# A change to a kernel

A Trainium2 kernel in raw Bass. Each change is traced through the code before it is run; then its result is given, and at the end why.

## The inputs

The reference program's inputs, by name, type and shape:

~~~text
L0_attn_x: float32 [4, 2048, 512]
L0_attn_W_in: float32 [2048, 512]
L0_attn_conv_w: float32 [1024, 1, 4]
L0_attn_conv_b: float32 [1024]
L0_attn_W_B: float32 [64, 1024]
L0_attn_W_C: float32 [1024, 64]
L0_attn_D_param: float32 [1024]
L0_attn_W_out: float32 [512, 1024]
L0_attn_ln_gamma: float32 [512]
L0_attn_ln_beta: float32 [512]
L0_ffn_gate_w: float32 [8, 512]
L0_ffn_ln_gamma: float32 [512]
L0_ffn_ln_beta: float32 [512]
L0_ffn_fc1s: float32 [8, 2048, 512]
L0_ffn_b1s: float32 [8, 2048]
L0_ffn_fc2s: float32 [8, 512, 2048]
L0_ffn_b2s: float32 [8, 512]
~~~

## The kernel

This version passes the check below. Parts that the changes do not touch are left out, as marked.

~~~python
from contextlib import ExitStack
import concourse.bass as bass
from concourse import mybir
from concourse.alu_op_type import AluOpType as ALU
F32 = mybir.dt.float32
F32R = mybir.dt.float32r
BF16 = mybir.dt.bfloat16
U32 = mybir.dt.uint32
ACT = mybir.ActivationFunctionType
AX = mybir.AxisListType
RADD = bass.bass_isa.ReduceOp.add
P = 128
N, D, C, S, E, F = 8192, 512, 1024, 64, 8, 2048
SEQ = 2048
TB = 512
NB = N // TB
BPS = SEQ // TB
J = TB // P
NT = N // P
KD = D // P
NC_ = C // P
NW = 2 * NC_
FT = F // P
CAP = N // E
XW = D + E
EPS = 1e-5
# ... lines 27 to 33 stand in the diff
        self.nc, self.stack, self.counts = nc, stack, []
    def count(self, name, start=1):
        c = self.stack.enter_context(self.nc.semaphore(name))
        self.counts.append((c, start))
# ... lines 38 to 45 stand in the diff
        self.nc, self.stack, self.counts = nc, stack, counts
        self.count, self.tick = counts.count, counts.tick
        self.ends_at = {}
    def sb(self, name, shape, dt=F32):
        tile = self.stack.enter_context(self.nc.sbuf_tensor(name, shape, dt))
        self.ends_at[name] = self.nc.sbuf_base
        return tile
# ... lines 53 to 56 left out
class RowEnds:
    def __init__(self, m, t, banks):
# ... lines 59 to 65 left out
        self.gamma = m.sb("ln_g", [P, D])
# ... lines 67 to 72 left out
        self.row_scale = m.sb("row_scale", [P, NT])
        self.row_shift = m.sb("row_shift", [P, NT])
# ... lines 75 to 91 left out
        self.d_tick = m.tick("m_dtick")
    def load_x(self, sp, b, j, first_turn=False):
# ... lines 94 to 96 left out
    def store(self, sp, b, j):
        sp.wait_ge(self.c_fin, b * J + j + 1 + 1)
        sp.dma_start(self.out[b, j], self.res[j][:, :]).then_inc(self.c_st[j], 16)
    def twice_scale(self, pool, b):
        pool.wait_ge(self.c_s, b * J + 1)
        pool.sem_inc(self.p_tick, 1)
        pool.tensor_copy(self.twice[:, :], self.row_scale[:, bass.ds(b * J, J)]).then_inc(self.c_tw, 1)
        pool.wait_ge(self.c_tw, 2 * b + 1 + 1)
        pool.sem_inc(self.p_tick, 1)
        pool.tensor_scalar(self.twice[:, :], self.twice[:, :], 1.0, None, ALU.add).then_inc(self.c_tw, 1)
    def normal_rows(self, act, b, j):
        act.wait_ge(self.c_xt[j], 16 * (b + 1) + 1)
        act.wait_ge(self.c_po, b * J + 1)
        here = bass.ds(b * J + j, 1)
        act.activation(self.xn_rows[j][:, :], self.x_rows[j][:, :], ACT.Identity, bias=self.row_shift[:, here],
                       scale=self.row_scale[:, here]).then_inc(self.c_nr, 1)
    def sum_rows(self, act, b, j):
        act.wait_ge(self.c_nr, b * J + j + 1 + 1)
        act.wait_ge(self.c_tw, 2 * b + 2 + 1)
        here = bass.ds(b * J + j, 1)
        act.activation(self.x_rows[j][:, :], self.x_rows[j][:, :], ACT.Identity, bias=self.row_shift[:, here],
                       scale=self.twice[:, j:j + 1]).then_inc(self.c_s, 1)
    def add_beta(self, pool, b, j):
        pool.wait_ge(self.c_s, b * J + j + 1 + 1)
        pool.tensor_tensor(self.x_rows[j][:, :], self.x_rows[j][:, :], self.beta[:, :],
                           ALU.add).then_inc(self.c_sb, 1)
    def inverse_std(self, pool, b):
# ... lines 124 to 126 left out
        pool.sem_inc(self.p_tick, 1)
        pool.tensor_scalar(self.std[:, :], self.mv[:, :, 1], EPS, None, ALU.add).then_inc(self.c_eps, 1)
        pool.wait_ge(self.c_eps, b + 1 + 1)
        pool.tensor_tensor(self.rstd[:, :], self.std[:, :], self.half[:, :], ALU.pow).then_inc(self.c_rs, 1)
    def take(self, dve, b, j):
# ... lines 132 to 134 left out
        dve.tensor_tensor(self.res[j][:, :], self.po[j][:, :], self.xn_rows[j][:, :],
                          ALU.add).then_inc(self.c_po, 1)
    def statistics(self, dve, b, j):
# ... lines 138 to 144 left out
        dve.sem_inc(self.d_tick, 1)
        dve.bn_aggr(self.mv[:, j, :], self.stats[:, j, :]).then_inc(self.c_mv, 1)
    def scale(self, dve, b, j):
# ... lines 148 to 150 left out
        dve.scalar_tensor_tensor(out=self.res[j][:, :], in0=self.res[j][:, :], scalar=self.mv[:, j, 0:1],
                                 in1=self.gamma[:, :], op0=ALU.subtract, op1=ALU.mult).then_inc(self.c_g, 1)
    def finish(self, dve, b, j):
        n = b * J + j
        dve.wait_ge(self.c_g, n + 1 + 1)
        dve.wait_ge(self.c_rs, b + 1 + 1)
        dve.wait_ge(self.c_sb, n + 1 + 1)
        dve.scalar_tensor_tensor(out=self.res[j][:, :], in0=self.res[j][:, :], scalar=self.rstd[:, j:j + 1],
# ... lines 159 to 164 stand in the diff
        self.c_row_end = m.count("g_nb")
        self.c_gate_t = m.count("g_t")
        self.c_scores = m.count("g_se")
# ... lines 168 to 171 left out
        self.c_th = m.count("m_th")
        self.c_tl = m.count("m_tl")
        self.c_t = m.count("m_t")
# ... lines 175 to 181 stand in the diff
        self.wc_hh = m.sb("wc_hh", [P, C], F32R)
        self.wc_lh = m.sb("wc_lh", [P, C], F32R)
        self.cw = m.sb("cw", [P, NC_, 4])
        self.cb = m.sb("cb", [P, NC_])
        self.dp = m.sb("dp", [P, NC_])
def stage_gate(mem, t, gates, ident, w, ends, ew, banks, sums):
    R = 4
    NG = NB // R
# ... lines 190 to 212 stand in the diff
    c_raw = ends.c_raw
    c_wh = m.count("g_wh")
    c_wl = sums.c_in_low
    c_gd = sums.c_gate_rows
    c_xs = sums.c_xt_store
    c_bn = m.count("g_bn")
# ... lines 219 to 230 left out
    c_sh = m.count("g_sh")
    c_sl = sums.c_small_low
    c_ta = sums.c_tanh
# ... lines 234 to 252 stand in the diff
        pe.wait_ge(c_sr, b + 1 + 1)
        pe.wait_ge(c_ta, b + 1)
        pe.sem_inc(t_tick, 1)
# ... lines 256 to 258 left out
        last.then_inc(c_sc, 1)
    def turn_tanh(act, b):
        act.wait_ge(c_sc, b + 1 + 1)
# ... lines 262 to 268 stand in the diff
        turn_scores(pe, NB - 1)
    def end_tanh(act):
        turn_tanh(act, NB - 1)
    def sync(sp):
        def load_raw(b, i, first=False):
            if not first:
                sp.wait_ge(c_wl, b - R + 1 + 1)
            sp.dma_start(w_raw[i][:, :], t["w_in"][:, bass.ds(b, 1), :].rearrange("p o d -> p (o d)")
                         ).then_inc(c_raw[i], 16)
        def load_x(b, i):
            sp.dma_start(xt[i][:, :, :], x_v[at(b)]).then_inc(c_x[i], 16)
        def store_xt(b, i):
            sp.wait_ge(c_tc, (b + 1) * KD + 1)
            sp.dma_start(xs_v[at(b)], xnt[i][:, :, :]).then_inc(c_xs[i], 16)
        def group(h, first=False, last=False):
            for i in range(R):
# ... lines 285 to 300 stand in the diff
        with sp.Fori(1, NG - 2) as h:
            group(h)
        sp.dma_start(staged2[0:S, 0:2, :], t["w_c"]).then_inc(c_win, 16)
# ... lines 304 to 306 left out
        sp.dma_start(w.cw[:, :, :], t["conv_w"]).then_inc(c_win, 16)
        sp.dma_start(w.cb[:, :], t["conv_b"]).then_inc(c_win, 16)
        sp.dma_start(w.dp[:, :], t["d_param"]).then_inc(c_win, 16)
# ... lines 310 to 316 stand in the diff
        pool.wait_ge(c_id, 0 + 1)
        pool.memset(ident[:, :], 0.0).then_inc(c_id, 1)
        pool.memset(half[:, :], -0.5).then_inc(c_id, 1)
        pool.wait_ge(c_id, 2 + 1)
        pool.affine_select(out=ident[:, :], in_=ident[:, :], compare_op=ALU.not_equal, fill=1.0,
                           base=0, pattern=[[-1, P]], channel_multiplier=1).then_inc(c_id, 1)
        def turn(b, i):
            here = bass.ds(at(b) * J, J)
            pool.wait_ge(c_mv, (b + 1) * J + 1)
            pool.wait_ge(c_rs, b + 1)
            if type(b) is not int or b >= 2:
                pool.wait_ge(c_xn, (b - 1) * J + 1)
            pool.sem_inc(p_tick, 1)
            pool.tensor_scalar(std[:, :], mv[i % 2][:, :, 1], EPS, None, ALU.add).then_inc(c_eps, 1)
# ... lines 331 to 333 left out
            pool.tensor_tensor(shift[i % 2][:, :], mv[i % 2][:, :, 0], rstd[i % 2][:, :],
                               ALU.mult).then_inc(c_nb, 1)
            pool.wait_ge(c_nb, 4 * b + 1 + 1)
            pool.sem_inc(p_tick, 1)
            pool.tensor_scalar(shift[i % 2][:, :], shift[i % 2][:, :], -1.0, None, ALU.mult).then_inc(c_nb, 1)
            pool.wait_ge(c_nb, 4 * b + 2 + 1)
            pool.sem_inc(p_tick, 1)
            pool.tensor_copy(ends.row_scale[:, here], rstd[i % 2][:, :]).then_inc(c_nb, 1)
            pool.tensor_copy(ends.row_shift[:, here], shift[i % 2][:, :]).then_inc(c_nb, 1)
        def w_low(b, i):
            tile = bass.ds(b, 1)
            pool.wait_ge(c_wh, b + 1 + 1)
            pool.sem_inc(p_tick, 1)
# ... lines 347 to 349 left out
        for i in range(R):
# ... lines 351 to 353 left out
        with pool.Fori(1, NG - 1) as h:
            for i in range(R):
                turn(h * R + i, i)
                w_low(h * R + i - 1, (i - 1) % R)
        for i in range(R):
            turn(NB - R + i, i)
            w_low(NB - R + i - 1, (i - 1) % R)
        w_low(NB - 1, R - 1)
# ... lines 362 to 367 left out
    def vector(dve):
        def statistics(b, h, i):
            dve.wait_ge(c_x[i], h * 16 + 16 + 1)
# ... lines 371 to 374 left out
            if type(b) is not int or b >= 2:
                dve.wait_ge(c_nb, (b - 1) * 4 + 1)
                dve.wait_ge(c_xn, (b - 1) * J + 1)
            dve.sem_inc(d_tick, 1)
            for j in range(J):
                dve.bn_aggr(mv[i % 2][:, j, :], stats[:, j, :]).then_inc(c_mv, 1)
        def normalise(b, i):
            dve.wait_ge(c_rs, b + 1 + 1)
            for j in range(J):
                dve.tensor_scalar(xt[i][:, j, :], xt[i][:, j, :], mv[i % 2][:, j, 0:1],
                                  rstd[i % 2][:, j:j + 1], ALU.subtract, ALU.mult).then_inc(c_xn, 1)
        def group(h, first=False, last=False):
            for i in range(R):
                b = h * R + i
                normalise(b, i)
                if first and i == 0:
                    statistics(1, 0, 1)
                if not (last and i >= R - 2):
                    statistics(b + 2, h + 1 if i >= R - 2 else h, (i + 2) % R)
                if not (first and i == 0):
                    gate_values(dve, b - 1)
        statistics(0, 0, 0)
        group(0, first=True)
# ... lines 398 to 400 left out
        dve.tensor_scalar(staged2[:, 3, :], staged2[:, 2, :], INPUT_FACTOR, None,
                          ALU.mult).then_inc(c_id, 1)
# ... lines 403 to 407 left out
    def tensor(pe):
        def group(h, first=False):
            for i in range(R):
                b = h * R + i
                pe.wait_ge(c_xn, (b + 1) * J + 1)
                for k in range(KD):
                    pe.wait_ge(c_tc, ((b - 1) * KD + k + 1 if not (first and i == 0) else 0) + 1)
# ... lines 415 to 418 left out
                if not (first and i == 0):
                    turn_scores(pe, b - 1)
                pe.wait_ge(c_sr, b + 1)
                for k in range(KD):
                    pe.wait_ge(c_tc, b * KD + k + 1 + 1)
                    pe.matmul(pst, gw[:, k, :], xnt[i][:, k, :], start=(k == 0),
                              stop=(k == KD - 1)).then_inc(c_se, 1)
        pe.wait_ge(c_id, 3 + 1)
        pe.wait_ge(c_gw, 16 + 1)
        group(0, first=True)
        with pe.Fori(1, NG) as h:
            group(h)
    def scalar(act):
        def w_high(b, h, i):
            act.wait_ge(c_raw[i], h * 16 + 16 + 1)
            tile = bass.ds(b, 1)
            act.copy(w_h[:, tile, :].rearrange("p o d -> p (o d)"), w_raw[i][:, :]).then_inc(c_wh, 1)
        def group(h, first=False, last=False):
            for i in range(R):
                b = h * R + i
                if last and i == R - 1:
                    w_high(b, h, i)
                if not first:
                    act.wait_ge(c_xs[i], h * 16 + 1)
                for k in range(KD):
                    act.wait_ge(c_t, b * KD + k + 1 + 1)
                    act.copy(xnt[i][:, k, :], pt[k][:, :]).then_inc(c_tc, 1)
                    if last and i == R - 1:
                        act.copy(ew.yt_h[0][:, k, :], pt[k][:, :]).then_inc(c_th, 1)
                if not (first and i == 0):
                    turn_tanh(act, b - 1)
                if not (last and i == R - 1):
# ... lines 451 to 454 left out
        group(0, first=True)
# ... lines 456 to 460 left out
        act.wait_ge(c_id, 4 + 1)
# ... lines 462 to 464 left out
class Experts:
    def __init__(self, m, t, ends):
# ... lines 467 to 474 left out
        self.gamma = m.sb("f_ln_g", [P, D])
# ... lines 476 to 496 left out
        self.p_tick, self.d_tick = ends.p_tick, ends.d_tick
# ... lines 498 to 500 left out
    def take_list(self, pool, g, i):
        pool.wait_ge(self.c_idx, 16 + 1)
        pool.sem_inc(self.p_tick, 1)
        pool.tensor_copy(self.idx_c[i][:, :], self.idx[:, bass.ds(g * J, J)]).then_inc(self.c_ix, 1)
    def gather(self, pool, g, j, i=0):
        pool.wait_ge(self.c_ix, g + 1 + 1)
        pool.wait_ge(self.c_kp, g + 1)
        pool.sem_inc(self.p_tick, 1)
        pool.indirect_dma_start(
            out=self.rows[:, j, 0:D], out_offset=None, in_=self.t["x"][:, :],
            in_offset=bass.IndirectOffsetOnAxis(ap=self.idx_c[i][:, j:j + 1], axis=0),
        ).then_inc(self.c_ga[j], 16)
    def gather_gates(self, pool, g, j, i=0):
        pool.wait_ge(self.c_mv, (g + 1) * J + 1)
        pool.sem_inc(self.p_tick, 1)
        pool.indirect_dma_start(
            out=self.rows[:, j, D:XW], out_offset=None, in_=self.t["gate_rows"][:, :],
            in_offset=bass.IndirectOffsetOnAxis(ap=self.idx_c[i][:, j:j + 1], axis=0),
        ).then_inc(self.c_ga[j], 16)
    def inverse_std(self, pool, g, half):
        for j in range(J):
# ... lines 522 to 524 left out
            pool.sem_inc(self.p_tick, 1)
            pool.tensor_scalar(self.std[:, j:j + 1], self.mv[:, j, 1:2], 1.0 + EPS, EPS * EPS, ALU.mult,
                               ALU.add).then_inc(self.c_eps, 1)
# ... lines 528 to 530 left out
    def statistics(self, dve, g, j):
# ... lines 532 to 537 left out
        dve.sem_inc(self.d_tick, 1)
        dve.bn_aggr(self.mv[:, j, :], self.stats[:, j, :]).then_inc(self.c_mv, 1)
    def normalise(self, dve, g, j):
# ... lines 541 to 545 left out
        dve.scalar_tensor_tensor(out=self.rows[:, j, 0:D], in0=self.rows[:, j, 0:D], scalar=self.mv[:, j, 0:1],
                                 in1=self.gamma[:, :], op0=ALU.subtract, op1=ALU.mult).then_inc(self.c_g, 1)
        dve.wait_ge(self.c_g, n + 1 + 1)
        dve.scalar_tensor_tensor(out=self.rows[:, j, 0:D], in0=self.rows[:, j, 0:D], scalar=self.rstd[:, j:j + 1],
                                 in1=self.beta[:, :], op0=ALU.mult, op1=ALU.add).then_inc(self.c_nm, 1)
# ... lines 551 to 566 left out
TQ = NT // (HOT_BLOCKS * len(HOT_AT))
LAST = NB - 1
assert HOT_BLOCK + HOT_BLOCKS == LAST
class Lists:
    def __init__(self, m, gates, thr, slots_d, ew, sums):
        EN = E * NT
        self.gates, self.thr, self.slots_d, self.ew = gates, thr, slots_d, ew
# ... lines 574 to 577 left out
        self.hi = m.sb("l_hi", [P, E, NT], BF16)
        self.lo = m.sb("l_lo", [P, E, NT], BF16)
# ... lines 580 to 584 left out
        self.before = m.sb("l_before", [P, P], BF16)
# ... lines 586 to 588 left out
        self.tile_no = m.sb("l_tile", [P, NT])
# ... lines 590 to 595 left out
        self.c_v = m.count("l_v")
# ... lines 597 to 607 left out
    def constants(self, pool, c_set, n):
# ... lines 609 to 615 left out
        pool.iota(self.tile_no[:, :], [[1, NT]], base=0, channel_multiplier=0,
# ... lines 617 to 621 left out
    def done(self, dve, ins):
        ins.then_inc(self.c_v, 1)
        self.v += 1
        dve.wait_ge(self.c_v, self.v + 1)
    def masks(self, dve):
        thr_b = self.thr[:, :].rearrange("p (e o) -> p e o", o=1).to_broadcast([P, E, NT])
# ... lines 628 to 630 left out
    def running(self, dve, pb, n, run):
        dve.wait_ge(self.c_pre, n + 1)
        for e in range(E):
            w = slice(e * NT, (e + 1) * NT)
            ins = dve.tensor_tensor_scan(run[:, w], self.one[:, 0:1].to_broadcast([P, NT]), pb[:, w], 0.0,
                                         ALU.mult, ALU.add)
            if e < E - 1:
                ins.then_inc(self.c_v, 1)
# ... lines 639 to 642 left out
    def plus_before(self, dve, pb, n, run):
        dve.wait_ge(self.c_pre, n + 1)
        dve.wait_ge(self.c_pu, n - 1 + 1)
        dve.tensor_tensor(run[:, :], run[:, :], pb[:, :], ALU.add).then_inc(self.c_pu, 1)
    def gt_running(self, dve, pb):
        self.running(dve, pb, 1, self.run_gt)
        self.done(dve, dve.tensor_copy(self.total[:, :],
                                       self.by_expert(self.run_gt[:, :])[:, :, NT - 1:NT].rearrange("p e o -> p (e o)")))
# ... lines 651 to 654 left out
    def add_total(self, dve):
        dve.wait_ge(self.c_pu, 4 + 1)
        total = self.total[:, :].rearrange("p (e o) -> p e o", o=1).to_broadcast([P, E, NT])
        self.done(dve, dve.tensor_tensor(self.by_expert(self.run_eq[:, :]), self.by_expert(self.run_eq[:, :]), total,
                                         ALU.add))
    def only_kept(self, dve, n, run, mask):
        dve.wait_ge(self.c_pu, n + 1)
        self.done(dve, dve.scalar_tensor_tensor(out=run[:, :], in0=run[:, :], scalar=NONE, in1=mask[:, :],
                                                op0=ALU.subtract, op1=ALU.mult))
    def slots(self, dve):
        self.done(dve, dve.scalar_tensor_tensor(out=self.run_gt[:, :], in0=self.run_gt[:, :], scalar=NONE,
                                                in1=self.run_eq[:, :], op0=ALU.add, op1=ALU.add))
# ... lines 667 to 691 left out
    def place(self, pe, pb, i, first, last):
        pe.wait_ge(self.c_hi1, i + 1 + 1)
        pe.wait_ge(self.c_til, (i + 1) * TQ + 1)
        for r in range(TQ):
            for g in range(2):
                ex = slice(g * EG, (g + 1) * EG)
                ins = pe.matmul(pb[:, g * 256:(g + 1) * 256], self.hi1[i % 2][:, r, ex, :].rearrange("p e l -> p (e l)"),
                                self.lov[i % 2][:, r, ex, :, :].rearrange("p e v l -> p (e v l)"),
                                start=first and r + g == 0,
                                stop=last and r == TQ - 1 and g == 1)
        ins.then_inc(self.c_q, 1)
    def gather_up(self, dve, pb, k):
# ... lines 704 to 707 left out
        else:
            dve.wait_ge(self.c_both, k + 1)
            dve.tensor_tensor(both, both, pb[:, :], ALU.add).then_inc(self.c_both, 1)
    def tokens(self, dve):
        dve.wait_ge(self.c_both, HOT_BLOCKS + 1)
        dve.wait_ge(self.c_til, NT + 1)
        for x in range(EG):
            q, w = slice(x * HI, (x + 1) * HI), x * 2 * LO
            dve.scalar_tensor_tensor(out=self.token_f[q, :, :], in0=self.both[q, :, w + LO:w + 2 * LO],
                                     scalar=float(P), in1=self.both[q, :, w:w + LO],
                                     op0=ALU.mult, op1=ALU.add).then_inc(self.c_v, 1)
            self.v += 1
        dve.wait_ge(self.c_v, self.v + 1)
# ... lines 721 to 728 left out
def stage_mixer(mem, t, gates, thr, ident, w, ends, ew, banks, sums, slots_d, gate_ends):
# ... lines 730 to 762 left out
    p_tick, d_tick = ends.p_tick, ends.d_tick
# ... lines 764 to 771 left out
    c_x = m.count("m_x")
    c_hi = m.count("m_hi")
    c_ho = sums.c_ho
    c_ev = m.count("m_ev")
    c_cv = sums.c_cv
# ... lines 777 to 792 left out
    c_ge = m.count("m_ge")
# ... lines 794 to 802 left out
    def sync(sp):
# ... lines 804 to 812 left out
        def turn(b):
            sp.wait_ge(c_tl, (b + 1) * KD + 1)
            load_rows(b + 1)
            for j in range(J):
                ends.store(sp, b - 1, j)
                ends.load_x(sp, b, j)
        def expert_tile(b, i):
            sp.wait_ge(c_ag, b * NW + i + 1 + 1)
            ew.load(sp, 0, i)
        def last_turn(b):
# ... lines 823 to 828 stand in the diff
            ends.load_x(sp, b, 0)
            expert_tile(b, 13)
            expert_tile(b, 14)
            ends.store(sp, b - 1, 1)
            ends.load_x(sp, b, 1)
            expert_tile(b, 15)
            ends.store(sp, b - 1, 2)
            ends.load_x(sp, b, 2)
            ends.store(sp, b - 1, 3)
# ... lines 838 to 848 left out
            store_wo(c)
            load_raw(4 + c)
        for c in range(4, NC_):
            store_wo(c)
        with sp.Fori(1, LAST) as b:
            turn(b)
        for dst, src in ((ew.gamma, t["f_ln_g"]), (ew.beta, t["f_ln_b"])):
            sp.dma_start(dst[:, :], src.to_broadcast([P, D])).then_inc(ew.c_small, 16)
        last_turn(LAST)
    def gpsimd(pool):
        pool.wait_ge(sums.c_gate_t, NB * KD + 1)
        pool.wait_ge(sums.c_scores, NB * KD + 1)
# ... lines 861 to 868 left out
        pool.tensor_scalar(cand[:, :], thr[:, :], step[:, 0:1], None, ALU.add).then_inc(c_cand, 1)
# ... lines 870 to 873 left out
        def halo_in(b, c, first_turn=False):
# ... lines 875 to 879 left out
            if not (first_turn and c < 2):
                pool.wait_ge(c_cv, TAPS * (n - 1) + 1)
                pool.wait_ge(c_ho, n - 1 + 1)
            pool.sem_inc(p_tick, 1)
            pool.tensor_copy(xin[c % 2][:, 0:3], halo[:, c, :]).then_inc(c_hi, 1)
        def halo_out(b, c):
            n = b * NC_ + c
            pool.wait_ge(c_x, n + 1 + 1)
            pool.wait_ge(c_hi, n + 1 + 1)
            pool.sem_inc(p_tick, 1)
            pool.tensor_copy(halo[:, c, :], xin[c % 2][:, TB:TB + 3]).then_inc(c_ho, 1)
        def new_sequence(b):
            pool.wait_ge(c_hi, NC_ * b + 1)
            pool.wait_ge(c_ho, NC_ * b + 1)
            pool.sem_inc(p_tick, 1)
            pool.tensor_copy(halo[:, :, :].rearrange("p c o -> p (c o)"), zeros[:, :]).then_inc(c_h0, 1)
        def load_wo(b, c):
            pool.wait_ge(c_ws, 16 * NC_ + 1)
            pool.wait_ge(c_o, b * NC_ + c - WO + 1 + 1)
            pool.sem_inc(p_tick, 1)
            pool.dma_start(wo[:, c % WO, :, :], wo_d[c]).then_inc(c_wo[c % WO], 16)
        def turn(b, last=False):
# ... lines 902 to 905 left out
            for c in range(NC_):
                halo_out(b, c)
                if c + 2 < NC_:
# ... lines 909 to 915 stand in the diff
            pool.wait_ge(c_ul, (b + 1) * NC_ + 1)
            ends.twice_scale(pool, b - 1)
            for j in range(J):
                ends.add_beta(pool, b - 1, j)
            ends.inverse_std(pool, b - 1)
            if last:
# ... lines 922 to 927 stand in the diff
        pool.wait_ge(c_h0, 1 + 1)
        halo_in(0, 0, True)
# ... lines 930 to 939 left out
        with pool.Fori(1, NB // BPS - 1) as q:
            new_sequence(q * BPS)
            pool.wait_ge(c_h0, q + 1 + 1)
            pool.sem_inc(p_tick, 1)
# ... lines 944 to 947 left out
        pool.sem_inc(p_tick, 1)
        with pool.Fori(NB - BPS, LAST) as b:
            turn(b)
        turn(LAST, last=True)
    def scalar(act):
# ... lines 953 to 966 left out
        def in_a(b, c, first_turn=False):
            n = b * NC_ + c
            if not (first_turn and c < 2):
                act.wait_ge(c_cv, TAPS * (n - 1) + 1)
                act.wait_ge(c_ho, n - 1 + 1)
            act.wait_ge(c_ag, b * NW + c + 1 + 1)
            act.copy(xin[c % 2][:, 3:3 + TB], ring[c % 2][:, :]).then_inc(c_x, 1)
            act.wait_ge(c_yl, b * NC_ + 1)
            act.activation(u[:, c, :], ring[c % 2][:, :], ACT.Identity, bias=w.cb[:, c:c + 1],
                           scale=w.cw[:, c, 3:4]).then_inc(c_ev, 1)
        def u_pair(b, c):
            n = b * NC_ + c
            act.wait_ge(c_cv, TAPS * (n + 1) + 1)
# ... lines 980 to 989 left out
            act.wait_ge(c_ag, b * NW + NC_ + c + 1 + 1)
            act.activation(sg[:, c % SG, :], ring[c % 2][:, :], ACT.Silu).then_inc(c_ev, 1)
# ... lines 992 to 998 stand in the diff
            act.copy(h_hl[0:S, :], h[0:S, :]).then_inc(c_hh, 1)
        def y_high(b, c):
# ... lines 1001 to 1004 left out
        def turn(b, first_turn=False, hot=None, last=False):
            def side(c):
                if hot is not None:
                    for k, at in enumerate(HOT_AT):
                        if at == START and c == START + k or at >= 0 and at == c:
# ... lines 1010 to 1019 left out
            if not first_turn:
                ends.sum_rows(act, b - 1, 0)
                ends.sum_rows(act, b - 1, 1)
# ... lines 1023 to 1025 left out
            if not first_turn:
                ends.sum_rows(act, b - 1, 2)
                ends.sum_rows(act, b - 1, 3)
# ... lines 1029 to 1052 left out
            for k in range(KD):
# ... lines 1054 to 1058 left out
                    t_high(b, k)
                elif k >= 1:
                    group_high(k - 1)
# ... lines 1062 to 1069 stand in the diff
        for i in range(4):
            act.wait_ge(sums.c_xt_store[i], 16 * (NB // 4 - i // 3) + 1)
        act.wait_ge(c_set, 7 + 1)
# ... lines 1073 to 1077 left out
        turn(LAST, last=True)
    def vector(dve):
        dve.wait_ge(sums.c_small_in, 16 * 8 + 1)
        dve.wait_ge(c_set, 7 + 1)
        def t_low(n, k, last=False):
# ... lines 1083 to 1085 left out
        def conv(b, c):
# ... lines 1087 to 1090 left out
            for q in range(1, TAPS + 1):
                dve.wait_ge(c_cv, TAPS * n + q - 1 + 1)
                dve.scalar_tensor_tensor(out=u[:, c, :], in0=x_[:, 3 - q:3 - q + TB],
                                         scalar=w.cw[:, c, 3 - q:4 - q], in1=u[:, c, :],
                                         op0=ALU.mult, op1=ALU.add).then_inc(c_cv, 1)
# ... lines 1096 to 1099 left out
        def scan(b):
            dve.wait_ge(c_b, (b + 1) * NC_ + 1)
            dve.wait_ge(c_ho, (b + 1) * NC_ + 1)
# ... lines 1103 to 1105 left out
            dve.tensor_tensor_scan(h, decay[:, 0:1].to_broadcast([P, TB]), pb[:, :], carry[:, 0:1],
                                   ALU.mult, ALU.add).then_inc(c_h, 1)
# ... lines 1108 to 1112 left out
        def y_turn(b, c):
            n = b * NC_ + c
            dve.wait_ge(c_c, n + 1 + 1)
            dve.scalar_tensor_tensor(out=u[:, c, :], in0=u[:, c, :], scalar=w.dp[:, c:c + 1],
                                     in1=pc[:, :], op0=ALU.mult, op1=ALU.add).then_inc(c_y1, 1)
            dve.wait_ge(c_ev, b * NW + NC_ + c + 1 + 1)
            dve.wait_ge(c_y1, n + 1 + 1)
            dve.tensor_tensor(u[:, c, :], u[:, c, :], sg[:, c % SG, :], ALU.mult).then_inc(c_y2, 1)
# ... lines 1121 to 1124 left out
        def count(n):
            dve.wait_ge(c_cand, n + 1 + 1)
            dve.wait_ge(c_cnt, n + 1)
            dve.tensor_tensor(ge, gates[:, :, :],
                              cand[:, :].rearrange("p (e o) -> p e o", o=1).to_broadcast([P, E, NT]),
                              ALU.is_ge).then_inc(c_ge, 1)
            dve.wait_ge(c_ge, n + 1 + 1)
            dve.tensor_reduce(cnt[:, :], ge, AX.X, ALU.add).then_inc(c_cnt, 1)
        def halve(n, sums_at):
            dve.wait_ge(c_tot, n + 1 + 1)
            dve.tensor_scalar(gain[:, :], sums_at[:, 0:E], float(CAP), step[:, 0:1],
                              ALU.is_ge, ALU.mult).then_inc(c_gain, 1)
            dve.wait_ge(c_gain, n + 1 + 1)
            dve.tensor_tensor(thr[:, :], thr[:, :], gain[:, :], ALU.add).then_inc(c_thr, 1)
            dve.tensor_scalar(step[:, :], step[:, :], 0.5, None, ALU.mult).then_inc(c_thr, 1)
            dve.wait_ge(c_thr, 2 * n + 2 + 1)
            dve.tensor_scalar(cand[:, :], thr[:, :], step[:, 0:1], None, ALU.add).then_inc(c_cand, 1)
# ... lines 1142 to 1177 left out
        def hots(k, c):
# ... lines 1179 to 1182 left out
            for i, at in enumerate(HOT_AT):
                if at == c:
# ... lines 1185 to 1197 left out
        def turn(b, with_end, side, lag=0):
# ... lines 1199 to 1229 left out
            for k in range(NC_ - 5 - lag, KD):
                t_low((b + 1) * KD + k, k, lag > 0)
                if lag:
                    sums.first_low(dve, k - 2)
# ... lines 1234 to 1244 left out
        dve.sem_inc(d_tick, 1)
        with dve.Fori(BPS, 2 * BPS) as b:
            turn(b, True, lambda c: bisect(b, c))
        for b in range(2 * BPS, NB):
            if b % BPS == 0:
                new_sequence(b)
                dve.wait_ge(c_car0, b // BPS + 1 + 1)
                dve.sem_inc(d_tick, 1)
# ... lines 1253 to 1262 left out
    def tensor(pe):
        def in_step(b, r):
            n = b * NW + r
            if r == 0:
                pe.wait_ge(c_tl, (b + 1) * KD + 1)
                if type(b) is int and b == 0:
# ... lines 1269 to 1282 left out
        def chan(b, c):
# ... lines 1284 to 1286 left out
            if c == 0:
                if type(b) is not int:
# ... lines 1289 to 1350 left out
        def hots(k, c):
            for i, at in enumerate(PLACE_AT):
                if at == c:
                    ls.place(pe, pb, k * len(HOT_AT) + i, i == 0, i == len(HOT_AT) - 1)
        def turn(b, first_turn, side, last=False):
# ... lines 1356 to 1395 left out
        def gate_pb(b):
            if type(b) is not int or b <= BISECT_BLOCKS:
# ... lines 1398 to 1410 left out
            turn(HOT_BLOCK + k, False, lambda c: hots(k, c))
        turn(LAST, False, lambda c: None, last=True)
# ... lines 1413 to 1419 stand in the diff
    w1h, w1l, w2h, w2l = [], [], [], []
    w1h.append(slot("w1h0"))
# ... lines 1422 to 1438 left out
    b1 = m.sb("b1", [P, (E + 1) * FT])
    b1c = [m.sb(f"b1c{i}", [P, FT]) for i in range(2)]
    first = m.sb("f_first", [P, J, FT])
# ... lines 1442 to 1445 left out
    all_out = NB * NC_
# ... lines 1447 to 1450 left out
    c_bias = m.count("f_bias")
    c_pad = m.count("f_pad")
    c_b1 = m.count("f_b1")
# ... lines 1454 to 1460 left out
    c_ge = m.count("f_ge")
    c_hh = m.count("f_hh")
    c_hl = m.count("f_hl")
    c_bw = m.count("f_bw")
# ... lines 1465 to 1473 stand in the diff
        for j in range(J):
            ends.store(sp, NB - 1, j)
# ... lines 1476 to 1482 left out
    def gpsimd(pool):
        def hold():
            pool.sem_inc(p_tick, 1)
        pool.wait_ge(sums.c_cv, 3 * all_out + 1)
        for j in range(J):
            pool.dma_start(first[:, j, :], t["b1"][:, 0:FT]).then_inc(c_sc[j], 16)
        pool.memset(b1[:, E * FT:(E + 1) * FT], 0.0).then_inc(c_pad, 1)
# ... lines 1490 to 1499 left out
        def scatter(g, i):
# ... lines 1501 to 1503 left out
            for j in range(J):
                pool.wait_ge(c_rw, g * J + j + 1 + 1)
                hold()
                pool.indirect_dma_start(
                    out=t["out"][:, :], in_=res[j][:, :], in_offset=None, compute_op=ALU.add,
# ... lines 1509 to 1515 stand in the diff
        with pool.Fori(0, E) as e:
            for i in range(2):
# ... lines 1518 to 1532 left out
    def first_high(act, s):
        act.wait_ge(sums.c_list_out, 16 + 1)
# ... lines 1535 to 1542 stand in the diff
            n = g * FT + s
            act.wait_ge(c_p2, J * (g * FT if s < 2 else n - 1) + 1)
            if i == 0 or s + 2 < FT:
                act.wait_ge(c_w[(s + 2) % FT], e * 32 + 32 + 1)
            else:
                act.wait_ge(c_w[(s + 2) % FT], e * 32 + 64 + 1)
            w_high(act, n + 2, s + 2)
# ... lines 1550 to 1557 stand in the diff
                g = 2 * e + i
                for s in range(FT):
                    n = g * FT + s
# ... lines 1561 to 1563 left out
                    act.wait_ge(c_b1, g + 1 + 1)
                    act.wait_ge(c_p1, n + 1 + 1)
                    act.activation(hid[s % 2][:, :], ph[s % 2][:, :], ACT.Gelu_apprx_tanh,
                                   bias=b1c[i][:, s:s + 1]).then_inc(c_ge, 1)
                    act.wait_ge(c_p2, J * (g * FT if s < 4 else n - 3) + 1)
                    act.wait_ge(c_ge, n + 1 + 1)
# ... lines 1570 to 1572 left out
                    if s - 1 in T_AT:
                        t_high(g + 1, T_AT.index(s - 1), 1 - i)
    def vector(dve):
        def t_low(g, k, i):
            dve.wait_ge(c_th, g * KD + k + 1 + 1)
            dve.tensor_tensor(yt_l[i][:, k, :], pt[k % 2][:, :], f(yt_h[i][:, k, :]),
                              ALU.subtract).then_inc(c_tl, 1)
# ... lines 1580 to 1589 stand in the diff
                ends.statistics(dve, NB - 1, 2 * s + 1)
            elif s < 2 + J:
                ends.scale(dve, NB - 1, s - 2)
                ends.finish(dve, NB - 1, s - 2)
        def pair(e, first=False):
            for i in range(2):
                g = 2 * e + i
                for s in range(FT):
# ... lines 1598 to 1607 left out
                    if first and i == 0:
                        tail(s)
                    if 3 <= s < 3 + J:
# ... lines 1611 to 1617 stand in the diff
                            dve.wait_ge(ends.c_st[j], 16 * NB + 1)
                        dve.wait_ge(c_sc[j], 16 * g + 16)
                        dve.wait_ge(c_kp, g + 1 + 1)
                        dve.tensor_scalar(res[j][:, :], b2[:, bass.ds(e, 1), :].rearrange("p o d -> p (o d)"),
                                          kept[i][:, j, bass.ds(e, 1)], None, ALU.mult).then_inc(c_bw, 1)
                    if s - 1 in T_AT:
                        t_low(g + 1, T_AT.index(s - 1), 1 - i)
                dve.wait_ge(c_bw, (g + 1) * J + 1)
                for j in range(J):
                    dve.wait_ge(c_p2, J * (g * FT + FT - 2) + 2 * (j + 1) + 1)
# ... lines 1628 to 1639 stand in the diff
    def tensor(pe):
        def three(dst, ah, al, bh, bl, start, stop):
            pe.matmul(dst, ah, bh, start=start, stop=False)
# ... lines 1643 to 1652 left out
        def hidden(g, s, i):
# ... lines 1654 to 1657 left out
            pe.wait_ge(c_ge, (g * FT if s < 2 else n - 1) + 1)
# ... lines 1659 to 1682 left out
        with pe.Fori(0, E) as e:
            for i in range(2):
                g = 2 * e + i
                hidden(g, 0, i)
                for s in range(1, FT - 1):
# ... lines 1688 to 1691 left out
                    if s - 1 in T_AT:
                        trn(g + 1, T_AT.index(s - 1))
                last_shares(g)
    return sync, gpsimd, vector, tensor, scalar
def build(nc, t):
    t["gate_rows"] = nc.dram_tensor("gate_rows", (N, E), F32, kind="Internal").ap()
# ... lines 1698 to 1700 left out
    with ExitStack() as stack:
        counts = Counts(nc, stack)
        m = Mem(nc, stack, counts)
        banks = [stack.enter_context(nc.psum_tensor(name, [P, TB], F32))
                 for name in ("po0", "po1", "po2", "po3", "ring0", "ring1", "pb", "pc")]
        gates = m.sb("gates", [P, E, NT])
# ... lines 1707 to 1714 stand in the diff
                gate = stage_gate(Mem(nc, tiles, counts), t, gates, ident, w, ends, ew, banks, sums)
            with ExitStack() as tiles:
                mixer = stage_mixer(Mem(nc, tiles, counts), t, gates, thr, ident, w, ends, ew, banks, sums, slots_d,
                                    gate[5:])
        with ExitStack() as tiles:
            experts = stage_experts(Mem(nc, tiles, counts), t, ident, ends, ew, banks, sums,
# ... lines 1721 to 1747 left out
SHAPES = {
    "x": (N, D), "gate_w": (P, KD, E), "w_in": (P, NW, KD * P), "conv_w": (P, NC_, 4), "conv_b": (P, NC_),
    "d_param": (P, NC_), "ln_g": (1, D), "ln_b": (1, D), "w_out": (P, NC_, D), "w_c": (S, 2, D), "w_b": (P, NC_ * S),
    "fc1": (E, FT, P, D), "fc2": (E, FT, P, D), "b1": (P, E * FT), "b2": (1, E * D), "f_ln_g": (1, D), "f_ln_b": (1, D),
}
def kernel(**i):
# ... lines 1754 to 1759 left out
    arrays = {
# ... lines 1761 to 1773 left out
        "b1": a["ffn_b1s"].reshape(E, FT, P).transpose(2, 0, 1).reshape(P, E * FT),
# ... lines 1775 to 1785 left out
~~~

## The check

Each version is built for the chip and then run in the instruction-level simulator with its race detector on. The run must end, and the outputs must be finite and agree with the reference within bounds. A version can fail by a data race, a semaphore race, a deadlock, NaN or inf, wrong values, a read of memory that it has not written, or a refusal by the build. The simulator fills memory that was never written with NaN and refuses most reads of bytes that still belong to an earlier tile. The race detector takes semaphore waits and drains, with what follows from them, as order. Queue order serves between TensorE's matmuls and transposes, except in the row-tile case below; on another engine it does not order a compute instruction's write after an earlier compute instruction's read, whatever the distance. It also counts as data races, when nothing orders them, two engines on one PSUM bank and 32-partition quadrant, reads included; two matmuls from different row tiles of one tiling mode into one bank and quadrant; and two Pool instructions in which different Q7 cores both read or both write the same 16 partitions, the cores being counted from each operand's start partition. A wait on an engine's compute instruction covers its earlier compute instructions. Most reads of SBUF or PSUM bytes last written under another tensor's name are refused, padding included.

## Change 1, to the kernel above

~~~diff
--- before.py
+++ after.py
@@ -27,7 +27,7 @@
 DECAY, INPUT_FACTOR = 0.95, 0.05
 LO = 32
 HI = CAP // LO
-GATE_GAP = 808
+GATE_GAP = 704
 EXPERT_GAP = 240
 class Counts:
     def __init__(self, nc, stack):
@@ -38,8 +38,8 @@
         return c
     def tick(self, name):
         return self.stack.enter_context(self.nc.semaphore(name))
-    def start(self, sp):
-        for c, start in self.counts:
+    def start(self, sp, counts):
+        for c, start in counts:
             sp.sem_inc(c, start)
 class Mem:
     def __init__(self, nc, stack, counts):
@@ -159,6 +159,7 @@
                                  in1=self.x_rows[j][:, :], op0=ALU.mult, op1=ALU.add).then_inc(self.c_fin, 1)
 class Between:
     def __init__(self, m):
+        begun = len(m.counts.counts)
         self.c_in_low = m.count("g_wl")
         self.c_gate_rows = m.count("g_gd")
         self.c_xt_store = [m.count(f"g_xs{i}") for i in range(4)]
@@ -175,7 +176,8 @@
         self.c_cv = m.count("m_cv")
         self.c_ho = m.count("m_ho")
         self.c_list_out = m.count("l_out")
-        self.first_high = self.first_low = None
+        self.counts = m.counts.counts[begun:]
+        self.first_high = self.first_low = self.first_bias = None
 class MixerWeights:
     def __init__(self, m):
         self.wb = m.sb("wb", [P, NC_, 2 * S], F32R)
@@ -190,23 +192,24 @@
     m = mem
     xt = [m.sb(f"g_x{i}", [P, J, D]) for i in range(R)]
     xnt = [m.sb(f"g_xnt{i}", [P, KD, TB]) for i in range(R)]
-    m.sb("g_gap", [P, GATE_GAP])
-    gv = m.sb("g_gv", [P, J, E])
     stats = m.sb("g_stats", [P, J, 6])
     mv = [m.sb(f"g_mv{i}", [P, J, 2]) for i in range(2)]
     std = m.sb("g_std", [P, J])
     rstd = [m.sb(f"g_rstd{i}", [P, J]) for i in range(2)]
     shift = [m.sb(f"g_shift{i}", [P, J]) for i in range(2)]
     half = m.sb("g_half", [P, J])
+    gw = m.sb("g_gw", [P, KD, E])
+    m.sb("g_gap", [P, GATE_GAP])
+    gv = m.sb("g_gv", [P, NT, E])
     sc_t = m.sb("g_sc_t", [E, TB])
     tanh = m.sb("g_tanh", [P, J * E])
-    gw = m.sb("g_gw", [P, KD, E])
     staged2 = m.over("g_staged2", ends.xn_end, J * D * 4, [P, 4, TB])
     pt = banks[0:KD]
     pst = banks[6][0:E, :]
     psc = banks[7][:, 0:J * E]
     w_raw = ends.res
     w_h, w_l = ew.w1, ew.w2
+    begun = len(m.counts.counts)
     c_id = m.count("g_id")
     c_gw = m.count("g_gw_in")
     c_x = [m.count(f"g_x_in{i}") for i in range(R)]
@@ -234,19 +237,16 @@
     c_v = sums.c_gates
     p_tick, d_tick = ends.p_tick, ends.d_tick
     t_tick = m.tick("g_ttick")
+    own = len(m.counts.counts)
     x_v = t["x"].rearrange("(b j p) d -> b p j d", p=P, j=J)
-    gd_v = t["gate_rows"].rearrange("(b j p) e -> b p j e", p=P, j=J)
+    gd_v = t["gate_rows"].rearrange("(n p) e -> p n e", p=P)
     xs_v = t["xt_rows"].rearrange("b p (k n) -> b p k n", k=KD)
     def at(b):
         return 0 if type(b) is int and b == NB - 1 else b + 1
-    def store(sp, b):
-        sp.wait_ge(c_v, b * 2 + 1 + 1)
-        sp.dma_start(gd_v[at(b)], gv[:, :, :]).then_inc(c_gd, 16)
     def gate_values(dve, b):
         dve.wait_ge(c_ta, b + 1 + 1)
-        dve.wait_ge(c_gd, 16 * b + 1)
         half_tanh = tanh[:, :].rearrange("p (j e) -> p j e", e=E)
-        dve.tensor_scalar(gv[:, :, :], half_tanh, 1.0, 0.5, ALU.add, ALU.mult).then_inc(c_v, 1)
+        dve.tensor_scalar(gv[:, bass.ds(at(b) * J, J), :], half_tanh, 1.0, 0.5, ALU.add, ALU.mult).then_inc(c_v, 1)
         dve.tensor_scalar(gates[:, :, bass.ds(at(b) * J, J)], tanh[:, :].rearrange("p (j e) -> p e j", e=E),
                           1.0, 0.5, ALU.add, ALU.mult).then_inc(c_v, 1)
     def turn_scores(pe, b):
@@ -262,7 +262,8 @@
         act.wait_ge(c_v, b * 2 + 1)
         act.activation(tanh[:, :], psc, ACT.Tanh).then_inc(c_ta, 1)
     def end_store(sp):
-        store(sp, NB - 1)
+        sp.wait_ge(c_v, 2 * NB + 1)
+        sp.dma_start(gd_v, gv[:, :, :]).then_inc(c_gd, 16)
     def end_values(dve):
         gate_values(dve, NB - 1)
     def end_scores(pe):
@@ -285,16 +286,17 @@
                 b = h * R + i
                 sp.wait_ge(c_t, (b + 1) * KD + 1)
                 load_x(NB - R + i if last else b + R, i)
-                if not (first and i == 0):
-                    store(sp, b - 1)
                 store_xt(b, i)
                 load_raw(NB - R + i if last else b + R, i)
         load_x(0, 0)
         sp.dma_start(gw[:, :, :], t["gate_w"]).then_inc(c_gw, 16)
         load_x(1, 1)
-        m.counts.start(sp)
+        m.counts.start(sp, m.counts.counts[begun:own])
+        m.counts.start(sp, sums.counts)
         for i in range(2, R):
             load_x(i, i)
+        m.counts.start(sp, m.counts.counts[:begun - len(sums.counts)])
+        m.counts.start(sp, m.counts.counts[own:])
         for i in range(R):
             load_raw(i, i, True)
         group(0, first=True)
@@ -310,7 +312,6 @@
         sp.dma_start(ends.gamma[:, :], t["ln_g"].to_broadcast([P, D])).then_inc(c_win, 16)
         sp.dma_start(ends.beta[:, :], t["ln_b"].to_broadcast([P, D])).then_inc(c_win, 16)
         for i in range(R):
-            store(sp, NB - R + i - 1)
             if i < R - 1:
                 store_xt(NB - R + i, i)
     def gpsimd(pool):
@@ -823,6 +824,7 @@
             ls.out(sp)
             for i in range(11):
                 expert_tile(b, i)
+            sums.first_bias(sp)
             expert_tile(b, 11)
             expert_tile(b, 12)
             ends.store(sp, b - 1, 0)
@@ -909,7 +911,7 @@
                     halo_in(b, c + 2)
                 if last and c == 3:
                     pool.wait_ge(c_tl, (LAST + 1) * KD + 1)
-                    pool.wait_ge(sums.c_gate_rows, 16 * NB + 1)
+                    pool.wait_ge(sums.c_gate_rows, 16 + 1)
                     ew.take_list(pool, 0, 0)
                 if last and c >= 4:
                     ew.gather(pool, 0, c - 4)
@@ -922,6 +924,7 @@
                 ew.inverse_std(pool, 0, ends.half)
                 for j in range(J):
                     ew.gather_gates(pool, 0, j)
+                ends.twice_scale(pool, b)
             for c in range(WO, NC_):
                 load_wo(b, c)
         new_sequence(0)
@@ -992,7 +995,7 @@
         def h_high(b):
             if type(b) is int and b == 0:
                 act.wait_ge(sums.c_gates, 2 * NB + 1)
-                act.wait_ge(sums.c_gate_rows, 16 * NB + 1)
+                act.wait_ge(sums.c_gate_rows, 16 + 1)
             act.wait_ge(c_c, b * NC_ + 1)
             act.wait_ge(c_h, b + 1 + 1)
             act.copy(h_hh[:, :], h).then_inc(c_hh, 1)
@@ -1062,8 +1065,11 @@
                 if last and k >= 2:
                     sums.first_high(act, k - 2)
                 ends.normal_rows(act, b, k)
+                if last and k >= 1:
+                    ends.sum_rows(act, b, k - 1)
             if last:
                 group_high(KD - 1)
+                ends.sum_rows(act, b, J - 1)
         act.wait_ge(sums.c_small_in, 16 * 8 + 1)
         act.wait_ge(sums.c_small_low, 2 + 1)
         act.wait_ge(sums.c_row_end, 4 * NB + 1)
@@ -1413,7 +1419,7 @@
     return sync, gpsimd, vector, tensor, scalar
 def stage_experts(mem, t, ident, ends, ew, banks, sums, gates_end):
     G = 2 * E
-    T_AT = (9, 11, 12, 13)
+    T_AT = (8, 9, 11, 12)
     m = mem
     def slot(name):
         return m.sb(name, [P, D], F32R)
@@ -1465,9 +1471,6 @@
     c_rw = m.count("f_rw")
     p_tick, d_tick = ew.p_tick, ew.d_tick
     def sync(sp):
-        sp.wait_ge(sums.c_cv, 3 * all_out + 1)
-        sp.wait_ge(sums.c_ho, all_out + 1)
-        sp.dma_start(b1[:, 0:E * FT], t["b1"]).then_inc(c_bias, 16)
         sp.wait_ge(ends.c_o, all_out + 1)
         sp.dma_start(b2[:, :, :].rearrange("p e d -> p (e d)"),
                      t["b2"].to_broadcast([P, E * D])).then_inc(ew.c_small, 16)
@@ -1509,7 +1512,6 @@
                     out_offset=bass.IndirectOffsetOnAxis(ap=idx_c[i][:, j:j + 1], axis=0),
                 ).then_inc(c_sc[j], 16)
         pool.wait_ge(sums.c_t, KD + 1)
-        ends.twice_scale(pool, NB - 1)
         for j in range(J):
             ends.add_beta(pool, NB - 1, j)
         ends.inverse_std(pool, NB - 1)
@@ -1535,8 +1537,19 @@
         act.wait_ge(c_w[s], 32 + 1)
         w_high(act, s, s)
     def first_low(dve, s):
+        if s == 1:
+            dve.wait_ge(c_bias, 16 + 1)
+            bias(dve, 0, 0, 0)
         w_low(dve, s, s)
-    sums.first_high, sums.first_low = first_high, first_low
+    def bias(dve, g, e, i):
+        dve.wait_ge(c_ge, (g - 1) * FT + 1 if type(g) is not int or g else 1)
+        dve.sem_inc(d_tick, 1)
+        dve.tensor_copy(b1c[i][:, :], b1[:, bass.ds(e * FT, FT)]).then_inc(c_b1, 1)
+    def first_bias(sp):
+        sp.wait_ge(sums.c_cv, 3 * all_out + 1)
+        sp.wait_ge(sums.c_ho, all_out + 1)
+        sp.dma_start(b1[:, 0:E * FT], t["b1"]).then_inc(c_bias, 16)
+    sums.first_high, sums.first_low, sums.first_bias = first_high, first_low, first_bias
     def scalar(act):
         def next_high(e, i, s):
             g = 2 * e + i
@@ -1550,8 +1563,6 @@
         def t_high(g, k, i):
             act.wait_ge(c_t, g * KD + k + 1 + 1)
             act.copy(yt_h[i][:, k, :], pt[k % 2][:, :]).then_inc(c_th, 1)
-        for j in range(J):
-            ends.sum_rows(act, NB - 1, j)
         act.wait_ge(ends.c_po, (NB - 1) * J + 1 + 1)
         with act.Fori(0, E) as e:
             for i in range(2):
@@ -1580,10 +1591,6 @@
         def keep(g, i):
             dve.wait_ge(c_rw, (g - 1) * J + 1)
             ew.keep(dve, g, i)
-        def bias(g, e, i):
-            dve.wait_ge(c_ge, (g - 1) * FT + 1 if type(g) is not int or g else 1)
-            dve.sem_inc(d_tick, 1)
-            dve.tensor_copy(b1c[i][:, :], b1[:, bass.ds(e * FT, FT)]).then_inc(c_b1, 1)
         def tail(s):
             if s < 2:
                 ends.statistics(dve, NB - 1, 2 * s)
@@ -1611,7 +1618,7 @@
                         ew.normalise(dve, g + 1, s - 3)
                     if s == J + 3:
                         keep(g + 1, 1 - i)
-                        bias(g + 1, e + i, 1 - i)
+                        bias(dve, g + 1, e + i, 1 - i)
                     if 8 <= s < 8 + J:
                         j = s - 8
                         if first and i == 0:
@@ -1628,12 +1635,10 @@
                     dve.scalar_tensor_tensor(out=res[j][:, :], in0=po[j][:, :],
                                              scalar=kept[i][:, j, bass.ds(e, 1)], in1=res[j][:, :],
                                              op0=ALU.mult, op1=ALU.add).then_inc(c_rw, 1)
-        dve.wait_ge(c_pad, 1 + 1)
-        dve.wait_ge(c_bias, 16 + 1)
-        bias(0, 0, 0)
         for j in range(J):
             ends.take(dve, NB - 1, j)
         dve.wait_ge(ew.c_small, 16 * 3 + 1)
+        dve.wait_ge(c_pad, 1 + 1)
         pair(0, True)
         with dve.Fori(1, E) as e:
             pair(e)
@@ -1707,8 +1712,8 @@
         thr = m.sb("threshold", [P, E])
         ident = m.sb("ident", [P, P])
         ends = RowEnds(m, t, banks)
+        ew = Experts(m, t, ends)
         sums = Between(m)
-        ew = Experts(m, t, ends)
         with ExitStack() as small:
             w = MixerWeights(Mem(nc, small, counts))
             with ExitStack() as tiles:
~~~

### Trace

1. Hunks in order.
- GATE_GAP goes from 808 to 704.
- `Counts.start` takes a list.
- `Between` keeps its own slice of counts and gains `first_bias`.
- In `stage_gate` the small tiles and `gw` move ahead of `g_gap`, and `gv` becomes [P, NT, E].
- The per-block `store` becomes one DMA in `end_store`, and the `c_gd` wait leaves `gate_values`.
- Semaphore starts split into four calls.
- `last_turn` issues `sums.first_bias` between expert tiles 10 and 11.
- Waits on `c_gate_rows` fall to 16 + 1.
- `twice_scale(b)` and `sum_rows(b, …)` move into the mixer's last turn.
- `T_AT` becomes (8, 9, 11, 12).
- `bias(0, 0, 0)` moves into `first_low(1)`, and the `c_pad` wait moves behind the takes.
- `ew` is made before `sums`.

2. Are all semaphores started exactly once? Creation order is now RowEnds, Experts, Between, then stage_gate. `begun` in the gate is the length after Between; the printed `MixerWeights` counts nothing. The calls cover [begun:own], `sums.counts`, [:begun - len(sums.counts)] and [own:]. These are gate, sums, ends plus ew, then mixer plus experts. The union is the whole list with no overlap. `own` is taken after `t_tick`, the last printed creation there. The sync body runs after later stages have appended, as the old single call needed.

3. Can a late start harm? `c_x[2]` and `c_x[3]` belong to the gate and start before their loads. `ends.c_raw` starts before `load_raw(i, i, True)`. Waits carry +1, so early increments and a late start reach the same sum. The `load_x` calls between have no wait, so SP reaches the last start.

4. Gate values. `gv[:, bass.ds(at(b) * J, J), :]` is written for b = 0 at tiles 4..7, for b = 7 at 32..35, for b = 14 at 60..63, and for b = 15 at 0..3. Each block owns its slice, so the dropped `c_gd` wait guarded a reuse that no longer exists. Output [P, 4, 8] matches `half_tanh`. `end_store` waits `c_v` ≥ 2*16 + 1 = 33, which the last block's second write reaches. All 64 tiles are then written under the name `g_gv`.

5. The store has source [P, 64, 8] and destination `"(n p) e -> p n e"` with the same shape. Runs are 32 bytes: 128 × 64 = 8192 runs over 16 engines, 512 each, far below the 65,535 the Trainium skill's DMA page allows on this queue. One DMA gives 16, so `c_gate_rows` ≥ 17 means it landed. Both printed waits were lowered to match. Gate rows are gathered behind `take_list`, which follows one of them on Pool.

6. Layout. The gap shrinks by 104 × 4 = 416 bytes and `gv` grows from 128 to 2048, so the gate ends about 1504 bytes later, a small growth. Ahead of the gap now sit stats 96, mv 64, six 16-byte tiles and gw 128: 384 bytes unpadded. Does a mixer tile overwrite them early? Their last readers (`statistics`, `normalise`, the Pool turn, the score matmuls with `gw`) all finish inside the gate body. What lives on into the mixer (`gv`, `sc_t`, `tanh`) stays behind the gap. Pool begins the mixer with `c_gate_t` and `c_scores`; ACT waits `c_row_end` ≥ 4*NB + 1; `h_high(0)` waits for `gv`'s store. The mixer's allocation lines are left out, so the exact overlay stays open, without a printed line that breaks it.

7. SP also loses the per-block wait on `c_v`. In the gate body's `group` its writes go to `xt` after `c_t` and to `w_raw` after `c_wl`, while `store_xt` reads after `c_tc`. Each retains its own wait. The mixer's opening loads are left out.

8. `first_bias` waits `c_cv` ≥ 3*128 + 1 and `c_ho` ≥ 128 + 1. Could SP wait for ever? Those need convs and halos of block 15, which need `c_ag` to index 7, `in_a` and Pool's `halo_out`. Pool's list wait in c == 3 follows `ls.out(sp)`, issued before the expert tiles. None of the printed conv or halo steps needs expert tile 11 or the later row loads, so SP proceeds.

9. Is `b1` free then? The same two waits guarded the same DMA before: conv reads and halo reads of the old bytes. Pool's memset of the last 16 columns and the `first` DMAs also rest on `c_cv`; `b1c` lies between them in allocation order.

10. `first_low(1)` on DVE waits `c_bias` ≥ 17, then copies `b1[:, 0:16]` to `b1c[0]`. That wait brings the `c_cv` and `c_ho` order with it, and columns 0..127 are written by the DMA. The pad is first needed for g = 16; `c_pad` is still waited before `pair(0, True)`. With g an int 0 the `c_ge` wait is 1, met by the start. DVE has finished the convs before this point, so no cycle.

11. `c_b1` now comes before the end of DVE's mixer work. Does ACT write `hid` too early? ACT still waits `ends.c_po` ≥ 15*4 + 2 before its loop, the first take, which follows all DVE mixer work. That closes it.

12. `sum_rows(15, 0)` at k = 1 waits `c_tw` ≥ 33. Pool's `twice_scale(15)` follows `inverse_std(0)` and `gather_gates`, whose `c_mv` ≥ 5 the statistics already gave. The expert rows must be normalised from that inverse before their transposes reach ACT's `group_high(0)`, so Pool is past that point independently of this wait. `c_s` ≥ 61 needs sums of block 14, early in ACT's turn; it also frees `twice`. No cycle.

13. The sum overwrites `x_rows[j]` after `c_nr` ≥ 60 + j + 2, the read by `normal_rows`. `add_beta` still waits `c_s`. Identity with pointer scale is legal on ScalarE.

14. `T_AT`: transposes fall at s = 9, 10, 12, 13. Rows are normalised at s = 3..6, before s = 9. At s = 13 ACT's `t_high(3)` needs the PE after share 12, which needs ACT's s = 12 only. PE's range ends at s = 14, so all four indices occur. Indices still alternate `pt[k % 2]`; the lines of `trn` are left out.

15. Forecast: no printed line fails. The riskiest access is the early `b1c`/`b1` write over mixer bytes, closed by `sp.wait_ge(sums.c_cv, 3 * all_out + 1)` with the `c_ho` wait and DVE's `c_bias` wait. The remaining doubt is the unprinted overlay behind the gate gap, where a fault would be a data race. A pass is the likelier end.

Verdict before the run: it passes the check (chance of passing: 72 in 100).

### Result

The version failed with a semaphore race.

~~~text
SemaphoreRace: Activation (I-12491) waits for semaphore $167 g_t >= 2, which can be met by SP (I-84) (incremented it to 1), PE (I-7264) (incremented it to 2) and also by PE (I-7264) (incremented it to 2), PE (I-7269) (incremented it to 3), PE (I-7274) (incremented it to 4), PE (I-7279) (incremented it to 5): on hardware the wait may pass after either.
~~~

## Trying a fix

ACT waits for `g_t` >= 2, meant as one start by SP (I-84) plus PE's first transpose (I-7264). PE's four increments I-7264, I-7269, I-7274 and I-7279 can meet it as well, so nothing puts SP's start before them. `g_t` is `c_gate_t` of `Between`. PE enters `group(0, first=True)` through waits on gate counters such as `c_gw` and `c_id`, and its waits on `c_tc` before the first transposes come without any need of `sums.counts`. The change starts `m.counts.counts[begun:own]` first and `sums.counts` after it, so a gate wait proves only the gate starts. In the old single loop the counters of `Between` were created and started before the gate's. The repair puts every `sums` start ahead of the gate starts that release the engines; exchanging the two calls covers `g_nb` and the rest too. The two later lists are not needed so early: `load_raw` follows them on SP, and ACT's `w_high` waits on `c_raw`.

~~~diff
--- before.py
+++ after.py
@@ -292,6 +292,6 @@
         sp.dma_start(gw[:, :, :], t["gate_w"]).then_inc(c_gw, 16)
         load_x(1, 1)
+        m.counts.start(sp, sums.counts)
         m.counts.start(sp, m.counts.counts[begun:own])
-        m.counts.start(sp, sums.counts)
         for i in range(2, R):
             load_x(i, i)
~~~

Any wait that includes a gate start now also covers every start in `sums.counts`, so PE's first increments of `g_t` come after SP's. The lists, totals and memory stay the same, and the order inside each list is the old one. The exchange should add no cycle, since no start waits. The remaining risk is a fault hidden behind this early stop: the unprinted overlays of the gate tiles or `b1c`, or a late start of an `ends` or mixer counter. Chance of passing: 77 in 100.

The patched version failed with a data race.

~~~text
RaceCondition: Single-core race (core 0)
WRITE(bis_step) without proper synchronization with prior op READ(g_tanh) which is DVE instruction #222, but this WRITE is only synchronized with DVE instructions through #221.
Prior Instruction I-2736 : DVE TensorScalarPtr wait:S[g_ta]>=16 out=[dt.float32@g_gv_set+480:[[512, 128], [1, 32]]] in=[dt.float32@g_tanh_set:[[32, 128], [1, 32]], 1, 0.5] op0=AluOpType.add reverse0=False op1=AluOpType.mult reverse1=False apply_transpose=False is_tensor_scalar_addr=False is_scalar_tensor_tensor=False is_tensor_tensor_scan=False negate_second_output=False  update:S[g_v]++1
Current Instruction I-1092 :  PL Memset out=[dt.float32@bis_step_set:[[1, 128], [1, 1]]] mode=Const constant=1065353216  update:S[m_set]++1
~~~

### A second try, on top of the first

The first fault is gone and one that it hid shows: the start order was right. Now Pool's mixer memset of `bis_step` (I-1092) lands on `g_tanh`, which DVE still reads in `gate_values(dve, 14)` (I-2736: `g_ta` >= 16, output at 480 in `g_gv`). Unpadded behind `xnt`, `g_tanh` lay at 808*4 + 128 + 256 + 2048 = 5664 bytes. The change puts it at 384 + 704*4 + 2048 + 2048 = 7296, 1632 further on. A Pool wait for block 14 would not do: `end_tanh` writes `tanh` again, and a wait for all gate values may deadlock, as the mixer's DVE first awaits `c_set`. The repair puts `sc_t` and `tanh` back in their old place. `ew.gamma`, 512 floats as `gv` needs, is loaded only before `last_turn`; `gw` fills the 128 bytes of the old `gv`.

~~~diff
--- before.py
+++ after.py
@@ -28,5 +28,5 @@
 LO = 32
 HI = CAP // LO
-GATE_GAP = 704
+GATE_GAP = 808
 EXPERT_GAP = 240
 class Counts:
@@ -193,4 +193,6 @@
     xt = [m.sb(f"g_x{i}", [P, J, D]) for i in range(R)]
     xnt = [m.sb(f"g_xnt{i}", [P, KD, TB]) for i in range(R)]
+    m.sb("g_gap", [P, GATE_GAP])
+    gw = m.sb("g_gw", [P, KD, E])
     stats = m.sb("g_stats", [P, J, 6])
     mv = [m.sb(f"g_mv{i}", [P, J, 2]) for i in range(2)]
@@ -199,7 +201,5 @@
     shift = [m.sb(f"g_shift{i}", [P, J]) for i in range(2)]
     half = m.sb("g_half", [P, J])
-    gw = m.sb("g_gw", [P, KD, E])
-    m.sb("g_gap", [P, GATE_GAP])
-    gv = m.sb("g_gv", [P, NT, E])
+    gv = ew.gamma[:, :].rearrange("p (n e) -> p n e", e=E)
     sc_t = m.sb("g_sc_t", [E, TB])
     tanh = m.sb("g_tanh", [P, J * E])
~~~

The small tiles, `sc_t` and `tanh` regain their passing offsets, and the gate ends 128 bytes sooner than in the kernel. The single store stays. `ew.gamma` is written whole by its own load before any printed read, and that load follows `store` calls whose `c_fin` rests on `h_high(0)`, which waits for `c_gate_rows`. The risks are an unprinted tile laid over `ew.gamma`, and `b1c` or `b1` written early over mixer bytes. Chance of passing: 73 in 100.

The patched version passed the check.

The run confirms the start order and the old offsets of `sc_t` and `tanh`; the patched version was not run on a chip. It cures both faults, keeps the single store and gives up placing the small tiles ahead of the gap. Before its load, `ew.gamma` is read by `sp.dma_start(gd_v, gv[:, :, :])`, against the forecast's "before any printed read". That forecast's `c_fin` chain from `h_high(0)` runs through left-out lines: a guess. The calls of `end_tanh` and `end_values` are left out too, so the try's case against a Pool wait is inferred.

## Why change 1 failed

The first rule comes from the message: a wait that different sets of increments can meet is a semaphore race. An increment that the wait did not count is safe when it is ordered after the wait or after the increments counted. Before the change, one loop over the counts in creation order, with `Between` ahead of the gate, gave that order.

The second run's rule: a tile used past the start of the next stage may share bytes with that stage's tiles only if their writes are ordered after that last use. The old offset kept `tanh` clear of `bis_step`.

On a chip (not run) this, the order of the starts, is harmless by the code's arithmetic: the start adds only 1, so 2 means at least one transpose finished, and a late start only delays ACT. Only the checker objects.

The trace in hindsight. Step 3 went wrong. Its line "Waits carry +1, so early increments and a late start reach the same sum" is sound for values on a chip, but it was taken as closing the matter. The checker's rule asks which increments can meet a wait, and step 3 never tested that for a count in `sums.counts`. It looked only at counts that DMAs raise.

The printed order would have shown it: `[begun:own]` first, then `sums.counts`, while PE's entry waits are `pe.wait_ge(c_id, 3 + 1)` and `pe.wait_ge(c_gw, 16 + 1)`, both on counts of the first call.

Step 2 checked that each count is started exactly once, and stopped short of the order of those starts against the first increments by other engines.

Step 6 measured how far the gate's end moves and called it "a small growth". It took "stays behind the gap" as enough for `gv`, `sc_t` and `tanh`, without asking where `tanh` itself had moved. It did leave the overlay open, and so did step 15, whose remaining doubt was the second fault, hidden behind the first. Step 15's "no printed line fails" falls with step 3.

To carry over. When a change reorders or splits the initial increments of semaphores, look at each count with a wait that its increments can meet in more than one way. There let the start be ordered before the other increments, for example through a wait on that count or on one started later on the same queue. A wait that needs every increment, such as `pe.wait_ge(c_gw, 16 + 1)`, does not need that order, nor does one whose uncounted increments are all ordered after the wait or after the increments counted; for the others, equal sums do not satisfy this checker. When a tile grows, recount the offset of each tile behind it that outlives its stage, not only the stage's end.
